# A change to a kernel

A Trainium2 kernel in raw Bass. Each change is traced through the code before it is run; then its result is given, and at the end why.

## The kernel

This version passes the check below. Parts that the changes do not touch are left out, as marked.

~~~python
import math
from contextlib import ExitStack
import numpy as np
import concourse.bass as bass
from concourse import mybir
F32 = mybir.dt.float32
# ... lines 7 to 12 stand in the diff
P = 128
NB = 4
S = 256
D = 256
DC = 128
NT = NB * S // P
TOK = NB * S
KD = D // P
HALF = TOK // 2
EPS = 1e-5
MASKED = -1e30
def nc_constants():
    r = np.arange(P)
    ident = np.eye(P, dtype=np.float32)
    later = np.where(r[None, :] > r[:, None], np.float32(MASKED), np.float32(0))
    pick = np.zeros((P, 16), np.float32)
    for n in range(16):
        for part in range(3):
# ... lines 31 to 64 left out
def pack_inputs(inp):
# ... lines 66 to 72 left out
        for name, rows, shape in LAYOUT[stage]:
# ... lines 74 to 84 left out
    def spread(w):
        return w.reshape(2, 4, 4, 8, -1).transpose(0, 2, 1, 3, 4).reshape(w.shape)
# ... lines 87 to 133 left out
class Sig:
    def __init__(self, nc, ctx, name, step):
        self.h = ctx.enter_context(nc.semaphore("s_" + name))
        self.step, self.base, self.sent = step, 0, 0
    def tick(self):
        self.sent += self.step
        return self.h, self.step
    def __call__(self, n):
        return self.h, self.base + n * self.step
    def now(self):
        return self.h, self.sent
class Kern:
    def __init__(self, nc, ctx, dram, out):
        self.nc, self.ctx, self.dram, self.out = nc, ctx, dram, out
        self.pe, self.act, self.dve, self.pool, self.sp = nc.tensor, nc.scalar, nc.vector, nc.gpsimd, nc.sync
        self.sigs = {}
        self.ps = ctx.enter_context(nc.psum_tensor("ps", [P, 8, 512], F32))
        sb = self.buffers(ctx, "")
        self.x = sb("x_res", [P, NT, D])
        self.ctxT = sb("ctxT_sb", [P, TOK])
        self.kf = sb("kf", [P, 880])
        self.kb = sb("kb", [P, 768], BF16)
        self.ident = self.kf[:, 0:P]
        self.cos = self.kf[:, 128:144].rearrange("p (q d) -> p q d", q=2)
        self.sin = self.kf[:, 144:160].rearrange("p (q d) -> p q d", q=2)
        self.ones = self.kf[:, 160:288]
        self.rank = self.kf[:, 288:352].rearrange("p (t e) -> p t e", t=NT)
        self.identb = self.kb[:, 0:128]
        self.mask_qk = self.kb[:, 128:256]
        self.mask_kq = self.kb[:, 256:384]
        self.onesb = self.kb[:, 384:512]
# ... lines 165 to 170 stand in the diff
        return self.sigs[name]
    def barrier(self):
        self.nc.all_engine_barrier()
        for s in self.sigs.values():
            s.base = s.sent
    def buffers(self, cx, tag):
        def sb(name, shape, dt=F32):
            return cx.enter_context(self.nc.sbuf_tensor(tag + name, shape, dt))
        return sb
    def load(self, name, dst, src):
        self.sp.dma_start(dst, src).then_inc(*self.sig("ld_" + name, 16).tick())
    def loaded(self, name):
        return self.sigs["ld_" + name].now()
    def weights(self, stage, kind, dst=None, cx=None):
# ... lines 185 to 187 left out
        at, views = 0, {}
        for name, rows, shape in LAYOUT[kind]:
            n = int(np.prod(shape))
            v = t[0:rows, at:at + n]
            if len(shape) == 2:
                v = v.rearrange("p (a b) -> p a b", a=shape[0])
            views[name] = v
            at += n
        self.w[stage] = views
def start(k, cx):
    k.sel = k.buffers(cx, "")("sel", [P, 16, P], BF16)
    k.load("x", k.x[:, :, :], k.dram["x"])
    k.load("kf", k.kf[:, :], k.dram["k_f32"])
    k.weights("l0a", "l0a", cx=cx)
    k.load("ctx", k.ctxT[:, :], k.dram["ctxT"])
    k.weights("l0x", "ssm", cx=cx)
# ... lines 204 to 209 stand in the diff
    dve.memset(k.kb[:, 384:512], 1.0)
    dve.tensor_copy(k.kb[:, 512:768], k.kf[:, 624:880])
    pool.wait_ge(*k.loaded("kf"))
    pool.tensor_copy(k.sel[:, :, :], k.kf[:, 352:368].unsqueeze(2).to_broadcast([P, 16, P]))
    dve.wait_ge(*k.loaded("x"))
    k.pe.wait_ge(*k.loaded("l0a"))
class Norm:
    def __init__(self, k, cx, tag, dst, src):
        sb = k.buffers(cx, tag)
        self.k, self.dst, self.src = k, dst, src
        self.st, self.mv, self.r = sb("st", [P, NT, 6]), sb("mv", [P, NT, 2]), sb("r", [P, NT])
    def dve(self, rms, nth=1):
        k, dve, v = self.k, self.k.dve, self.k.sig("v")
        st, mv, r, dst, src = self.st, self.mv, self.r, self.dst, self.src
        ms, sq, xn = k.sig("mean_square"), k.sig("root"), k.sig("normed")
        for i in range(NT):
            dve.bn_stats(st[:, i, :], src[:, i, :]).then_inc(*v.tick())
# ... lines 227 to 239 left out
        dve.reciprocal(r[:, :], r[:, :]).then_inc(*v.tick())
# ... lines 241 to 247 left out
    def act(self, nth=1):
        self.k.act.wait_ge(*self.k.sig("mean_square")(nth))
        self.k.act.activation(self.r[:, :], self.r[:, :], ACT.Sqrt).then_inc(*self.k.sig("root").tick())
QUARTERS = ((0, 0), (0, 4), (1, 0), (1, 4))
class Turned:
    def __init__(self, k, dst, src, scale=None):
        self.k, self.dst, self.src, self.scale = k, dst, src, scale
    def pe(self, ready):
        k, tp = self.k, self.k.sig("turned")
        for g, (c, t0) in enumerate(QUARTERS):
            k.pe.wait_ge(*ready(t0 + 4))
            for j in range(4):
                last = k.pe.transpose(k.ps[:, g, j * P:(j + 1) * P], self.src[:, t0 + j, c * P:(c + 1) * P], k.ident)
            last.then_inc(*tp.tick())
# ... lines 262 to 295 left out
def project_pe(k, t, out, xT, w, bias=None):
    n = w.shape[1]
    for c in range(n):
        last = k.pe.matmul(out, xT[:, c, t * P:(t + 1) * P], w[:, c, :], start=c == 0, stop=bias is None and c == n - 1)
    if bias is not None:
        last = k.pe.matmul(out, k.ones[0:1, :], bias, start=False, stop=True)
# ... lines 302 to 305 left out
        turn = Turned(k, oT, o)
# ... lines 307 to 311 left out
        def pe():
            for t in range(NT):
                turn.wait_tile(k.pe, t)
                project_pe(k, t, k.ps[:, (4 + t) % 8, 0:D], oT, wo, bias)
        def dve():
            for t in range(NT):
                k.dve.wait_ge(*pj(t + 1))
                k.dve.tensor_tensor(acc[:, t, :], acc[:, t, :], k.ps[:, (4 + t) % 8, 0:D], ALU.add).then_inc(*v.tick())
# ... lines 320 to 322 left out
class Scan:
    def __init__(self, k, cx, tag, wname):
        sb = k.buffers(cx, tag)
        self.k, self.tag, self.wname = k, tag, wname
        self.dt, self.du, self.y = sb("dt", [P, 2, NB, S]), sb("du", [P, 2, NB, S]), sb("y", [P, 2, NB, S])
        self.An = sb("A", [P, 2, 16])
        self.bs = [sb("bst", [P, NB, S], BF16), sb("cst", [P, NB, S], BF16)]
# ... lines 330 to 335 left out
        conv, ex, u_ok = k.sig("conv"), k.sig("conv_exp"), k.sig("u_ready")
# ... lines 337 to 459 left out
    def steps(self, cx, banks):
        k, sb = self.k, self.k.buffers(cx, self.tag)
        self.b_bank, self.c_bank, self.one = banks[0], banks[-1], len(banks) == 1
        self.dA, self.dBu, self.h, self.hc = (sb(n, [P, 2, 2, S]) for n in ("dA", "dBu", "h", "hc"))
        self.b_ps, self.c_ps, self.decay = k.sig("scan_b"), k.sig("scan_c"), k.sig("scan_decay")
        self.drive, self.state, self.seen, self.summed = k.sig("scan_drive"), k.sig("scan_state"), k.sig("scan_seen"), k.sig("scan_sum")
        k.dve.memset(self.dA[:, :, :, 0:1], 0.0).then_inc(*k.sig("v").tick())
        k.act.wait_ge(*k.sig("v").now())
    def row(self, t, d):
        return t[:, d].rearrange("p b s -> p (b s)")
    def pe_b(self, i):
        k, n, hf = self.k, i // 2, i % 2
        if i:
            k.pe.wait_ge(*self.drive(2 * i))
            if self.one:
                k.pe.wait_ge(*self.seen(2 * i))
        k.pe.matmul(self.b_bank, self.sel_row(n), self.bs[0][:, 2 * hf:2 * hf + 2, :].rearrange("p b s -> p (b s)"),
                    start=True, stop=True).then_inc(*self.b_ps.tick())
    def pe_c(self, i):
        k, n, hf = self.k, i // 2, i % 2
# ... lines 480 to 487 left out
    def act(self, i):
        k, n, bb = self.k, i // 2, slice(2 * (i % 2), 2 * (i % 2) + 2)
        for d in range(2):
            if i:
                k.act.wait_ge(*self.state(2 * (i - 1) + d + 1))
            k.act.activation(self.dA[:, d, :, 1:S], self.dt[:, d, bb, 1:S], ACT.Exp, scale=self.An[:, d, n:n + 1]).then_inc(*self.decay.tick())
    def dve_drive(self, i):
        k, bb = self.k, slice(2 * (i % 2), 2 * (i % 2) + 2)
        k.dve.wait_ge(*self.b_ps(i + 1))
        for d in range(2):
            k.dve.tensor_tensor(self.row(self.dBu, d), self.du[:, d, bb].rearrange("p b s -> p (b s)"), self.b_bank, ALU.mult).then_inc(*self.drive.tick())
    def dve_scan(self, i):
        k = self.k
        for d in range(2):
            k.dve.wait_ge(*self.decay(2 * i + d + 1))
            k.dve.wait_ge(*self.drive(2 * i + d + 1))
            k.dve.tensor_tensor_scan(self.row(self.h, d), self.row(self.dA, d), self.row(self.dBu, d), 0.0, ALU.mult, ALU.add).then_inc(*self.state.tick())
# ... lines 505 to 523 left out
        gate, gated, back = k.sig("gate"), k.sig("gated"), k.sig("scan_back")
# ... lines 525 to 559 left out
def woven_attention(k, tag, q, kk, v, o, H, KV, hd, causal, scan=None):
    pe, act, dve, pool, sp, ps = k.pe, k.act, k.dve, k.pool, k.sp, k.ps
    K, NB2, NP, NG = 6 * hd, q.shape[1] // 2, H // 2, H // 4
    w0 = P if causal else S
    w1 = P if causal else S
    scale = 1.0 / math.sqrt(hd)
# ... lines 566 to 574 left out
    cleared, head_hi, head_mid, head_lo, spread = k.sig("cleared"), k.sig("head_hi"), k.sig("head_mid"), k.sig("head_lo"), k.sig("spread")
    v_ok, stacked, st_act, st_dve = k.sig("v_ready"), k.sig("stack_turned"), k.sig("stack_act"), k.sig("stack_dve")
    unit_ps, unit_max, max_turned, max_taken, max_split = k.sig("unit_ps"), k.sig("unit_max"), k.sig("max_turned"), k.sig("max_taken"), k.sig("max_split")
    rows = k.sig("max_rows", 16)
# ... lines 579 to 592 left out
                uses += [("turn", it, g) for g in turn_groups(s)]
# ... lines 594 to 598 left out
        sb = k.buffers(cx, tag)
# ... lines 600 to 606 left out
        def steps():
            for it in range(NB2 + 2):
                for s in range(NP):
                    yield it, s
# ... lines 611 to 896 left out
def small_attention(k, tag, hs, q, kk, vv, o):
    pe, act, dve, pool, sp, ps = k.pe, k.act, k.dve, k.pool, k.sp, k.ps
    hd, R, PAR, NJ, KJ, KS, NB2, causal = hs.hd, hs.R, hs.PAR, hs.NJ, hs.KJ, hs.KS, hs.NB2, hs.causal
    H, K, NO, SPO, NU, NB_ = hs.H, 3 * hs.hd, len(hs.octets), len(hs.parts), len(hs.units), 3 if hs.causal else 2
    NC = NO * SPO
    scale = 1.0 / math.sqrt(hd)
# ... lines 903 to 907 left out
    rows = k.sig("max_rows", 16)
# ... lines 909 to 934 left out
        kind, b, i = uses[place[u] - 2]
# ... lines 936 to 942 left out
    with ExitStack() as cx:
        sb = k.buffers(cx, tag)
# ... lines 945 to 1057 left out
            def high(b, is_q):
                src, st, n = (q, sq, H) if is_q else (kk, sk, KS)
                if b:
                    act.wait_ge(*turned(NT_ * b))
                    act.wait_ge(*dup_ok(2 * b))
                act.copy(st[:, :, :, 0:hd], heads_of(src, b, n)).then_inc(*hi_ok.tick())
# ... lines 1064 to 1104 left out
            def low(b, is_q):
                src, st, n, at = (q, sq, H, hd) if is_q else (kk, sk, KS, 2 * hd)
                dve.wait_ge(*hi_ok(2 * b + is_q + 1))
                dve.tensor_tensor(st[:, :, :, at:at + hd], heads_of(src, b, n), st[:, :, :, 0:hd].bitcast(F32), ALU.subtract).then_inc(*lo_ok.tick())
# ... lines 1109 to 1156 left out
        def at_pool():
            for b in range(NB2):
                for is_q in range(2):
                    st, at = (sq, 2 * hd) if is_q else (sk, hd)
                    pool.wait_ge(*hi_ok(2 * b + is_q + 1))
                    pool.tensor_copy(st[:, :, :, at:at + hd].bitcast(F32), st[:, :, :, 0:hd].bitcast(F32)).then_inc(*dup_ok.tick())
        def at_sp():
            for b in range(NB2):
                sp.wait_ge(*max_taken(b + 1))
                for par in range(PAR):
                    for r in range(2):
                        at = R * par + K + r
# ... lines 1169 to 1176 left out
def l0_attention(k, scan):
    w, v = k.w["l0a"], k.sig("v")
    pe, act, dve, pool = k.pe, k.act, k.dve, k.pool
    pj, taken, kv_taken, ones_ok = k.sig("projected"), k.sig("q_taken"), k.sig("kv_taken"), k.sig("cleared")
    with ExitStack() as cx:
        sb = k.buffers(cx, "l0a_")
# ... lines 1183 to 1185 left out
        with ExitStack() as c2:
            s2 = k.buffers(c2, "l0a_")
            xn, xT, rot = s2("xn", [P, NT, D]), s2("xT", [P, 2, TOK]), s2("rot", [P, 40, 8])
# ... lines 1189 to 1220 left out
def top2_weights(k, tag, pr, ne, cx):
    sb, dve, v = k.buffers(cx, tag), k.dve, k.sig("v")
    best, hot = [sb("m0", [P, NT]), sb("m1", [P, NT])], [sb("h0", [P, NT, 8]), sb("h1", [P, NT, 8])]
    left, key, km, tot = sb("left", [P, NT, 8]), sb("key", [P, NT, 8]), sb("km", [P, NT]), sb("tot", [P, NT])
    def bc(t):
        return t[:, :].unsqueeze(2).to_broadcast([P, NT, ne])
    src = pr
    for r in range(2):
# ... lines 1229 to 1239 left out
        if r == 0:
            dve.wait_ge(*v.now())
            dve.scalar_tensor_tensor(left[:, :, 0:ne], hot[0][:, :, 0:ne], -4.0, s, ALU.mult, ALU.add).then_inc(*v.tick())
            src = left
    dve.tensor_tensor(tot[:, :], best[0][:, :], best[1][:, :], ALU.add).then_inc(*v.tick())
    dve.wait_ge(*v.now())
    dve.reciprocal(tot[:, :], tot[:, :]).then_inc(*v.tick())
    dve.wait_ge(*v.now())
    for r in range(2):
        dve.tensor_tensor(best[r][:, :], best[r][:, :], tot[:, :], ALU.mult).then_inc(*v.tick())
    dve.wait_ge(*v.now())
    for r in range(2):
        dve.tensor_tensor(hot[r][:, :, 0:ne], hot[r][:, :, 0:ne], bc(best[r]), ALU.mult).then_inc(*v.tick())
    dve.wait_ge(*v.now())
    dve.tensor_tensor(pr[:, :, 0:ne], hot[0][:, :, 0:ne], hot[1][:, :, 0:ne], ALU.add).then_inc(*v.tick())
def l0_ffn(k, scan):
    w = k.w["l0f"]
    with ExitStack() as cx:
        sb = k.buffers(cx, "l0f_")
        h, xT = sb("h", [P, NT, D]), sb("xT", [P, 2, TOK])
        with ExitStack() as c2:
            xn = k.buffers(c2, "l0f_")("xn", [P, NT, D])
# ... lines 1262 to 1268 left out
            k.act.wait_ge(*k.loaded("l0f"))
            k.dve.wait_ge(*k.loaded("l0f"))
            at_dve()
            ln.act(1)
            rn.act(2)
            turn.act()
            turn.pe(lambda n: normed(8 + n))
            k.barrier()
# ... lines 1277 to 1285 stand in the diff
    scale = 1.0 / math.sqrt(hd)
    slab_in, out_in = [k.sig("slab0", 16), k.sig("slab1", 16)], [k.sig("out0", 16), k.sig("out1", 16)]
    proj, q_sb, k_sb, v_sb = k.sig("projected"), k.sig("q_taken"), k.sig("k_taken"), k.sig("v_ready")
    scored, peaked, weighed, inverse, normed = k.sig("scored"), k.sig("unit_max"), k.sig("weighed"), k.sig("inverse"), k.sig("out_normed")
    turned, t_act, t_dve = k.sig("stack_turned"), k.sig("stack_act"), k.sig("stack_dve")
    product, taken, out_ps, added, vc = k.sig("product"), k.sig("out_copied"), k.sig("out_ps"), k.sig("added"), k.sig("v")
# ... lines 1292 to 1310 left out
        kind, a, i = uses[place[u] - 2]
# ... lines 1312 to 1318 left out
    with ExitStack() as cx:
        sb = k.buffers(cx, "l0f_")
        slab, out_w = sb("slab", [P, 2, 896]), sb("out_w", [P, 2, 512])
        qT, kT, vt = sb("qT", [P, 2, 2, TOK]), sb("kT", [P, 2, TOK]), sb("v", [P, 2, NT, hd])
        oT, pr, pT = sb("oT", [P, 2, 2, TOK]), sb("probs", [P, 3, 2, 384]), sb("probsT", [P, 2, 2, 384])
        neg, tot = sb("neg", [P, 3, 2, 2]), sb("tot", [P, 3, 2, 2])
        def at_pe():
            def project(g, i):
# ... lines 1327 to 1330 left out
                if i < 6:
                    hf, m2 = i // 3, i % 3
                    at, n = (512, P) if m2 == 2 else (0, D)
# ... lines 1334 to 1404 left out
        def at_act():
# ... lines 1406 to 1431 left out
            def take_out(u):
                g, b, p = split(u)
                act.wait_ge(*product(u + 1))
                if u % 8 == 0 and g >= 2:
                    act.wait_ge(*out_ps(4 * (g - 1)))
                act.copy(oT[:, g % 2, p, b * S:(b + 1) * S], ring("V", u, 0)[:, 0:S]).then_inc(*taken.tick())
# ... lines 1438 to 1447 left out
        def at_dve():
# ... lines 1449 to 1470 left out
            def add(g, i):
# ... lines 1472 to 1475 left out
                dve.tensor_tensor(hv, hv, ring("O", g, i), ALU.add).then_inc(*added.tick())
# ... lines 1477 to 1488 left out
        def at_pool():
# ... lines 1490 to 1496 left out
        def at_sp():
            for g in range(NG):
                if g >= 2:
                    sp.wait_ge(*proj(7 * (g - 1)))
                sp.dma_start(slab[:, g % 2, :], k.dram["g_l0f"][g, :, 0:896]).then_inc(*slab_in[g % 2].tick())
                if g >= 2:
                    sp.wait_ge(*out_ps(4 * (g - 1)))
                sp.dma_start(out_w[:, g % 2, :], k.dram["g_l0f"][g, :, 896:1408]).then_inc(*out_in[g % 2].tick())
            for s in (slab_in[0](4), slab_in[1](4), out_in[0](4), out_in[1](4)):
                sp.wait_ge(*s)
        at_pe()
        at_act()
        at_dve()
# ... lines 1510 to 1522 stand in the diff
        def at_pe():
            turn.pe(k.sig("normed"))
# ... lines 1525 to 1530 stand in the diff
            act.wait_ge(*taken(1))
            act.activation(pr[:, :, :], pr[:, :, :], ACT.Exp).then_inc(*ex.tick())
        def at_dve():
# ... lines 1534 to 1537 left out
            dve.tensor_reduce(mx[:, :], ps, AX.X, ALU.max).then_inc(*v.tick())
            dve.wait_ge(*v.now())
            dve.tensor_tensor(pr[:, :, :], ps, bc(mx), ALU.subtract).then_inc(*taken.tick())
            dve.wait_ge(*ex(1))
            dve.tensor_reduce(sm[:, :], pr[:, :, :], AX.X, ALU.add).then_inc(*v.tick())
            dve.wait_ge(*v.now())
# ... lines 1544 to 1699 stand in the diff
    pe, act, dve, pool, ps = k.pe, k.act, k.dve, k.pool, k.ps
    pj, taken, padded, conv = k.sig("projected"), k.sig("q_taken"), k.sig("cleared"), k.sig("conv")
    turned, kv_sb, f_ps, f_sb, kern_ps, kern_sb = k.sig("turned"), k.sig("kv_taken"), k.sig("freq_ps"), k.sig("freq_sb"), k.sig("kern_ps"), k.sig("kern_sb")
    pre, prod_d, prod_p, y_ps, y_ok = k.sig("pool_chain"), k.sig("prod_dve"), k.sig("prod_pool"), k.sig("y_ps"), k.sig("y_ready")
    with ExitStack() as cx:
        sb = k.buffers(cx, "l1a_")
        dft, q, kv = sb("dft", [P, 4, 2, 256]), sb("q", [P, 2, NB, S]), sb("kv", [P, 2, NB, S])
        k.load("dft", dft[:, :, :, :].rearrange("p a b c -> p (a b c)"), k.dram["k_dft"])
        for e in (pe, act, dve):
            e.wait_ge(*k.loaded("l1a"))
        with ExitStack() as c2:
            s2 = k.buffers(c2, "l1a_")
            xn, xT = s2("xn", [P, NT, D]), s2("xT", [P, 2, TOK])
# ... lines 1713 to 1715 left out
            def at_pe():
                turn.pe(k.sig("normed"))
                turn.wait_tile(pe, 7)
                for i, (n, dst, off, d, hf) in enumerate(JOBS):
                    if i >= 8:
                        pe.wait_ge(*taken(i - 7))
# ... lines 1722 to 1724 left out
            def at_act():
                norm.act()
                turn.act()
                for i, (n, dst, off, d, hf) in enumerate(JOBS):
                    act.wait_ge(*pj(i + 1))
                    act.activation(dst[:, d, 2 * hf:2 * hf + 2, off:off + S], ps[:, (4 + i) % 8, :].rearrange("p (b s) -> p b s", s=S),
                                   ACT.Identity, bias=w["b" + n][:, d:d + 1]).then_inc(*taken.tick())
# ... lines 1732 to 1753 left out
        with ExitStack() as c2:
# ... lines 1755 to 1760 left out
            def flat(t):
                return t.rearrange("p b d -> p (b d)")
# ... lines 1763 to 1837 left out
    def __init__(self, k, M, I):
        self.k, self.M, self.I = k, M, I
    def act(self, src, slot, n):
        k = self.k
        if n >= 3:
            k.act.wait_ge(*k.sig("quant_done")(n - 2))
        k.act.activation(self.I[:, slot, :], src, ACT.Square).then_inc(*k.sig("quant_sq").tick())
# ... lines 1845 to 1891 left out
    def at_pool():
        for i in range(C + 1):
            if i < C and not mine(i):
                quant.pool_mid(i % 3, i)
            if i:
                quant.pool_out(col(w8, i - 1), (i - 1) % 3, i - 1)
# ... lines 1898 to 1901 left out
    pe, act, dve, pool, ps = k.pe, k.act, k.dve, k.pool, k.ps
# ... lines 1903 to 1905 left out
    af_ok, done, down, o_sb, added = k.sig("act_f32"), k.sig("quant_done"), k.sig("down"), k.sig("out_copied"), k.sig("added")
    with ExitStack() as cx:
        sb = k.buffers(cx, "l1f_")
        raw = sb("raw", [P, 6144])
# ... lines 1910 to 1972 left out
            def take_out(t):
                act.wait_ge(*down(t + 1))
                if t >= 2:
                    act.wait_ge(*added(t - 1))
                act.copy(ob[:, t % 2, :], ps[:, 6 + t % 2, 0:D]).then_inc(*o_sb.tick())
# ... lines 1978 to 2013 left out
        def at_pool():
            for n in range(N + 1):
                if n:
                    if not mine(n - 1):
                        quant.pool_mid((n - 1) % 3, n - 1)
                    quant.pool_out(act8[:, (n - 1) // 8, (n - 1) % 8, :], (n - 1) % 3, n - 1)
# ... lines 2020 to 2031 left out
    pe, act, dve, pool, ps = k.pe, k.act, k.dve, k.pool, k.ps
# ... lines 2033 to 2035 left out
        sb = k.buffers(cx, "l2a_")
# ... lines 2037 to 2090 left out
            def at_pool():
                pool.memset(vv[:, :, :, :], 1.0).then_inc(*ones_ok.tick())
# ... lines 2093 to 2106 left out
    pe, act, dve, pool, sp, ps = k.pe, k.act, k.dve, k.pool, k.sp, k.ps
    hd, H, N = 128, 16, NB * 16
    scale = 1.0 / math.sqrt(hd)
# ... lines 2110 to 2114 left out
    p_ps, p_sb, product, o_sb, out_ps, added = k.sig("turned"), k.sig("probs_taken"), k.sig("product"), k.sig("out_copied"), k.sig("out_ps"), k.sig("added")
# ... lines 2116 to 2129 left out
        kind, b, i = uses[place[u] - 2]
# ... lines 2131 to 2136 left out
        return kt_sb(8 * b + i + 1) if kind == "turn" else vo_sb(i + 1)
    with ExitStack() as cx:
        sb = k.buffers(cx, "l2x_")
        xT, wk, wq, wvo = sb("xT", [P, 2, TOK]), sb("wk", [P, 2048]), sb("wq", [P, 2, 2048]), sb("wvo", [P, H, D])
# ... lines 2141 to 2156 left out
        rs, gg, mx, neg = sb("rs", [P, 2, 2, 2, H]), sb("gg", [P, 1]), sb("mx", [P, 3, 2]), sb("neg", [P, 3, 2])
        tot, rc = sb("tot", [P, 3, 2]), sb("rc", [P, 3, 2])
        pr, pT, oT = sb("probs", [P, 3, 2, S]), sb("pT", [P, 2, 2, S]), sb("oT", [P, 2, S])
# ... lines 2160 to 2340 left out
                dve.tensor_scalar(KT[b % 2][:, 2 * i:2 * i + 2, :].rearrange("p h s -> p (h s)"), bank("turn", b, i), gg[:, 0:1], None, ALU.mult).then_inc(*kt_sb.tick())
# ... lines 2342 to 2401 left out
    pe, act, dve, pool, sp, ps, v = k.pe, k.act, k.dve, k.pool, k.sp, k.ps, k.sig("v")
# ... lines 2403 to 2406 left out
        sb = k.buffers(cx, "l2f_")
        h, xT = sb("h", [P, NT, D]), sb("xT", [P, 2, TOK])
# ... lines 2409 to 2477 left out
        pr, cw = sb("pr", [P, NT, 8]), sb("cw", [P, NT, 8])
# ... lines 2479 to 2482 left out
    pe, act, dve, ps = k.pe, k.act, k.dve, k.ps
    pj, ex = k.sig("projected"), k.sig("router_exp")
    with ExitStack() as cx:
        xn = k.buffers(cx, "l2f_")("xn2", [P, NT, D])
        norm, turn = Norm(k, cx, "l2f_rn2", xn, h), Turned(k, xT, xn, w["ln2"])
# ... lines 2488 to 2514 left out
    pe, act, dve, pool, sp, ps, v = k.pe, k.act, k.dve, k.pool, k.sp, k.ps, k.sig("v")
    NE = 8
    ew_in = [k.sig("slab0", 16), k.sig("slab1", 16)]
    up1, up3, ex, gated, hidden, down, added = k.sig("up1"), k.sig("up3"), k.sig("relu"), k.sig("gated"), k.sig("g_hi"), k.sig("down"), k.sig("added")
    with ExitStack() as cx:
        sb = k.buffers(cx, "l2f_")
# ... lines 2521 to 2596 left out
    pe, act, dve, pool, ps = k.pe, k.act, k.dve, k.pool, k.ps
    pj, q_sb, ones_ok = k.sig("projected"), k.sig("q_taken"), k.sig("cleared")
    with ExitStack() as cx:
        sb = k.buffers(cx, "l3a_")
# ... lines 2601 to 2634 left out
    pe, act, dve, ps = k.pe, k.act, k.dve, k.ps
    pj, qk_sb, e_ps, neg, ex, prob = k.sig("projected"), k.sig("q_taken"), k.sig("scored"), k.sig("unit_max"), k.sig("weighed"), k.sig("prob_sums")
    p_ps, p_act, p_dve, o_ps = k.sig("stack_turned"), k.sig("stack_act"), k.sig("stack_dve"), k.sig("out_ps")
    with ExitStack() as cx:
        sb = k.buffers(cx, "l3x_")
        xn, xT, qk = sb("xn", [P, NT, D]), sb("xT", [P, 2, TOK]), sb("qk", [P, 2, TOK])
        at, aT, mx, sm = sb("at", [P, NT, D]), sb("aT", [P, 2, TOK]), sb("mx", [P, NT]), sb("sm", [P, NT])
        norm, turn = Norm(k, cx, "l3x_", xn, k.x), Turned(k, xT, xn)
# ... lines 2643 to 2705 left out
    pe, act, dve, pool, ps, v = k.pe, k.act, k.dve, k.pool, k.ps, k.sig("v")
    up1, up3, g_sb, ex, plus, gated, hidden = k.sig("up1"), k.sig("up3"), k.sig("g_taken"), k.sig("gelu"), k.sig("relu"), k.sig("gated"), k.sig("g_hi")
    scale_ps, down, added = k.sig("low_ps"), k.sig("down"), k.sig("added")
    NW, F = 4608, 6
    with ExitStack() as cx:
        sb = k.buffers(cx, "l3f_")
        raw = sb("raw", [P, 4876])
        k.weights("l3f", "l3f", raw)
        w = k.w["l3f"]
        w8, xT, hT = sb("w8", [P, NW]), sb("xT", [P, 2, TOK]), sb("hT", [P, 6, TOK])
# ... lines 2716 to 2745 left out
            def downward(t):
                pe.wait_ge(*hidden(F * (t // 4 + 1)))
                if t >= 2:
                    pe.wait_ge(*added(t - 1))
                for f in range(F):
                    last = pe.matmul(ps[:, 6 + t % 2, 0:D], hT[:, f, t * P:(t + 1) * P], wd[:, f, :], start=f == 0, stop=f == F - 1)
                last.then_inc(*down.tick())
# ... lines 2753 to 2795 left out
def store(k):
    done = k.sig("stored", 16)
    k.sp.dma_start(k.out, k.x[:, :, :]).then_inc(*done.tick())
    k.sp.wait_ge(*done.now())
# ... lines 2800 to 2838 left out
~~~

## The check

Each version is built for the chip and then run in the instruction-level simulator with its race detector on. The run must end, and the outputs must be finite and agree with the reference within bounds. A version can fail by a data race, a semaphore race, a deadlock, NaN or inf, wrong values, a read of memory that it has not written, or a refusal by the build. The simulator fills memory that was never written with NaN and refuses most reads of bytes that still belong to an earlier tile.

## Change 1, to the kernel above

~~~diff
--- before.py
+++ after.py
@@ -7,6 +7,7 @@
 F32R = mybir.dt.float32r
 BF16 = mybir.dt.bfloat16
 U32 = mybir.dt.uint32
+I32 = mybir.dt.int32
 ALU = mybir.AluOpType
 ACT = mybir.ActivationFunctionType
 AX = mybir.AxisListType
@@ -165,6 +166,7 @@
         self.ident_swap = self.kb[:, 512:640]
         self.mask_swap = self.kb[:, 640:768]
         self.w = {}
+        self.scratch = {n: nc.dram_tensor("scratch_" + n, (NBLK * BLOCK, D), F32, kind="Internal").ap() for n in ("rows", "results")}
     def sig(self, name, step=1):
         if name not in self.sigs:
             self.sigs[name] = Sig(self.nc, self.ctx, name, step)
@@ -204,6 +206,10 @@
     k.weights("l1x", "ssm", cx=cx)
     k.weights("l0f", "l0f", cx=cx)
     dve, pool = k.dve, k.pool
+    zero, zeroed = k.buffers(cx, "")("zero", [P, D]), k.sig("zeroed")
+    pool.memset(zero[:, :], 0.0).then_inc(*zeroed.tick())
+    k.sp.wait_ge(*zeroed.now())
+    k.load("clear", k.scratch["rows"].rearrange("(q p) d -> p q d", p=P), zero[:, :].unsqueeze(1).to_broadcast([P, NBLK * BLOCK // P, D]))
     dve.wait_ge(*k.loaded("kf"))
     dve.tensor_copy(k.kb[:, 0:128], k.ident)
     dve.tensor_copy(k.kb[:, 128:384], k.kf[:, 368:624])
@@ -1277,9 +1283,9 @@
         scan.prepare()
         l0f_attention(k, h, xT)
         with ExitStack() as c2:
-            pr = k.buffers(c2, "l0f_")("pr", [P, NT, 8])
-            l0f_router(k, h, xT, pr)
-            l0f_experts(k, scan, h, xT, pr)
+            xn, slots = k.buffers(c2, "l0f_")("xn2", [P, NT, D]), Slots(k, c2)
+            l0f_router(k, h, xT, xn, slots)
+            l0f_experts(k, scan, h, xn, slots)
 def l0f_attention(k, h, xT):
     pe, act, dve, pool, sp, ps = k.pe, k.act, k.dve, k.pool, k.sp, k.ps
     hd, NG, N = 64, 8, 64
@@ -1510,13 +1516,89 @@
         at_pool()
         at_sp()
         k.barrier()
-def l0f_router(k, h, xT, pr):
+BLOCK, NBLK = 256, 15
+class Slots:
+    def __init__(self, k, cx):
+        sb = k.buffers(cx, "l0f_")
+        self.k = k
+        self.hot, self.weight = [sb("hot0", [P, NT, 8]), sb("hot1", [P, NT, 8])], [sb("w0", [P, NT]), sb("w1", [P, NT])]
+        self.slot, self.expert = sb("slot", [P, 2, NT], U32), sb("expert", [P, NBLK], I32)
+        self.before, self.again, self.limit, self.block = sb("before", [P, P]), sb("again", [P, 8, NT]), sb("limit", [P, 4]), sb("block", [P, NBLK])
+        self.s = {n: sb("s_" + n, shape) for n, shape in (("left", [P, NT, 8]), ("key", [P, NT, 8]), ("km", [P, NT]), ("tot", [P, NT]),
+                  ("cnt", [P, 8, NT]), ("inc", [P, 8, NT]), ("exc", [P, 8, NT]), ("over", [P, 8, 4]), ("blocks", [P, 8]), ("end", [P, 8]),
+                  ("base", [P, 8]), ("at", [P, 8, NT]), ("pick", [P, NT, 8]), ("sl", [P, 2, NT]), ("past", [P, NBLK, 8]), ("ex", [P, NBLK]))}
+    def pool_constants(self):
+        pool, made = self.k.pool, self.k.sig("tables")
+        pool.memset(self.again[:, :, :], 1.0).then_inc(*made.tick())
+        for i in range(4):
+            pool.memset(self.limit[:, i:i + 1], 256.0 * i)
+        for j in range(NBLK):
+            last = pool.memset(self.block[:, j:j + 1], float(j))
+        last.then_inc(*made.tick())
+        pool.wait_ge(*made(1))
+        pool.memset(self.again[:, :, 0:1], 0.0).then_inc(*made.tick())
+    def pe(self):
+        k, s = self.k, self.s
+        pe, counted, ranked = k.pe, k.sig("counted"), k.sig("ranked")
+        flat = lambda t: t[:, :, :].rearrange("p e t -> p (e t)")
+        pe.wait_ge(*counted(1))
+        pe.matmul(k.ps[:, 5, 0:64], self.before[:, :], flat(s["cnt"]), start=True, stop=False)
+        pe.matmul(k.ps[:, 5, 0:64], k.ones, flat(s["exc"]), start=False, stop=True)
+        pe.matmul(k.ps[:, 6, 0:8], k.ones, s["inc"][:, :, NT - 1], start=True, stop=True).then_inc(*ranked.tick())
+    def dve(self, pr):
+        k, s, dve, v = self.k, self.s, self.k.dve, self.k.sig("v")
+        counted, ranked, sorted_ = k.sig("counted"), k.sig("ranked"), k.sig("sorted")
+        best, hot = self.weight, self.hot
+        def bc(t):
+            return t[:, :].unsqueeze(2).to_broadcast([P, NT, 8])
+        def step(op):
+            op.then_inc(*v.tick())
+            dve.wait_ge(*v.now())
+        dve.tensor_scalar(self.before[:, :], k.kf[:, 368:496], 0.0, None, ALU.is_lt)
+        src = pr
+        for r in range(2):
+            dve.wait_ge(*v.now())
+            step(dve.tensor_reduce(best[r][:, :], src[:, :, :], AX.X, ALU.max))
+            step(dve.tensor_tensor(s["key"][:, :, :], src[:, :, :], bc(best[r]), ALU.is_equal))
+            step(dve.tensor_tensor(s["key"][:, :, :], s["key"][:, :, :], k.rank, ALU.mult))
+            step(dve.tensor_reduce(s["km"][:, :], s["key"][:, :, :], AX.X, ALU.max))
+            step(dve.tensor_tensor(hot[r][:, :, :], s["key"][:, :, :], bc(s["km"]), ALU.is_equal))
+            if r == 0:
+                step(dve.scalar_tensor_tensor(s["left"][:, :, :], hot[0][:, :, :], -4.0, src[:, :, :], ALU.mult, ALU.add))
+                src = s["left"]
+        step(dve.tensor_tensor(s["cnt"][:, :, :].rearrange("p e t -> p t e"), hot[0][:, :, :], hot[1][:, :, :], ALU.add))
+        dve.wait_ge(*k.sig("tables")(3))
+        flat = lambda t: t[:, :, :].rearrange("p e t -> p (e t)")
+        step(dve.tensor_tensor_scan(flat(s["inc"]), flat(self.again), flat(s["cnt"]), 0.0, ALU.mult, ALU.add))
+        dve.tensor_tensor(s["exc"][:, :, :], s["inc"][:, :, :], s["cnt"][:, :, :], ALU.subtract).then_inc(*counted.tick())
+        step(dve.tensor_tensor(s["tot"][:, :], best[0][:, :], best[1][:, :], ALU.add))
+        step(dve.reciprocal(s["tot"][:, :], s["tot"][:, :]))
+        for r in range(2):
+            dve.tensor_tensor(best[r][:, :], best[r][:, :], s["tot"][:, :], ALU.mult)
+        dve.wait_ge(*ranked(1))
+        step(dve.tensor_tensor(s["over"][:, :, :], k.ps[:, 6, 0:8].unsqueeze(2).to_broadcast([P, 8, 4]),
+                               self.limit[:, :].unsqueeze(1).to_broadcast([P, 8, 4]), ALU.is_gt))
+        step(dve.tensor_reduce(s["blocks"][:, :], s["over"][:, :, :], AX.X, ALU.add))
+        step(dve.tensor_tensor_scan(s["end"][:, :], k.ones[:, 0:8], s["blocks"][:, :], 0.0, ALU.mult, ALU.add))
+        step(dve.tensor_tensor(s["base"][:, :], s["end"][:, :], s["blocks"][:, :], ALU.subtract))
+        step(dve.scalar_tensor_tensor(s["at"][:, :, :], s["base"][:, :].unsqueeze(2).to_broadcast([P, 8, NT]), float(BLOCK),
+                                      k.ps[:, 5, 0:64].rearrange("p (e t) -> p e t", e=8), ALU.mult, ALU.add))
+        for r in range(2):
+            step(dve.tensor_tensor(s["pick"][:, :, :], hot[r][:, :, :], s["at"][:, :, :].rearrange("p e t -> p t e"), ALU.mult))
+            step(dve.tensor_reduce(s["sl"][:, r, :], s["pick"][:, :, :], AX.X, ALU.add))
+        dve.tensor_copy(self.slot[:, :, :], s["sl"][:, :, :]).then_inc(*sorted_.tick())
+        step(dve.tensor_tensor(s["past"][:, :, :], s["end"][:, :].unsqueeze(1).to_broadcast([P, NBLK, 8]),
+                               self.block[:, :].unsqueeze(2).to_broadcast([P, NBLK, 8]), ALU.is_le))
+        step(dve.tensor_reduce(s["ex"][:, :], s["past"][:, :, :], AX.X, ALU.add))
+        step(dve.tensor_scalar(s["ex"][:, :], s["ex"][:, :], 7.0, None, ALU.min))
+        dve.tensor_copy(self.expert[:, :], s["ex"][:, :]).then_inc(*sorted_.tick())
+def l0f_router(k, h, xT, xn, slots):
     w, v = k.w["l0f"], k.sig("v")
     pe, act, dve = k.pe, k.act, k.dve
     pj, taken, ex = k.sig("projected"), k.sig("q_taken"), k.sig("router_exp")
     with ExitStack() as cx:
         sb = k.buffers(cx, "l0f_")
-        xn, mx, sm = sb("xn2", [P, NT, D]), sb("mx", [P, NT]), sb("sm", [P, NT])
+        pr, mx, sm = sb("pr", [P, NT, 8]), sb("mx", [P, NT]), sb("sm", [P, NT])
         norm, turn = Norm(k, cx, "l0f_rn2", xn, h), Turned(k, xT, xn, w["ln2"])
         def bc(t):
             return t[:, :].unsqueeze(2).to_broadcast([P, NT, 8])
@@ -1525,6 +1607,7 @@
             turn.wait_tile(pe, 7)
             for t in range(NT):
                 project_pe(k, t, k.ps[:, 4, t * 8:(t + 1) * 8], xT, w["gw"])
+            slots.pe()
         def at_act():
             norm.act()
             turn.act()
@@ -1544,156 +1627,212 @@
             dve.reciprocal(sm[:, :], sm[:, :]).then_inc(*v.tick())
             dve.wait_ge(*v.now())
             dve.tensor_tensor(pr[:, :, :], pr[:, :, :], bc(sm), ALU.mult).then_inc(*v.tick())
-            top2_weights(k, "l0f_t2", pr, 8, cx)
+            slots.dve(pr)
         at_pe()
         at_act()
         at_dve()
+        slots.pool_constants()
         k.barrier()
-def l0f_experts(k, scan, h, xT, pr):
+def l0f_experts(k, scan, h, xn, slots):
+    w = k.w["l0f"]
     pe, act, dve, pool, sp, ps = k.pe, k.act, k.dve, k.pool, k.sp, k.ps
-    NS, W = 32, 1536
-    raw_in = [k.sig("slab0", 16), k.sig("slab1", 16)]
-    x_hi, x_lo, w_hi, w_lo = k.sig("x_hi"), k.sig("x_lo"), k.sig("w_hi"), k.sig("w_lo")
-    up1, up3, relu, gated, g_hi, g_lo = k.sig("up1"), k.sig("up3"), k.sig("relu"), k.sig("gated"), k.sig("g_hi"), k.sig("g_lo")
-    down, added = k.sig("down"), k.sig("added")
+    NS, W, AHEAD = 4 * NBLK, 1536, 4
+    raw_in = [k.sig(f"slab{i}", 16) for i in range(4)]
+    rows_in = [k.sig("out0", 16), k.sig("out1", 16)]
+    spread, stored, fetched = k.sig("rows_spread", 16), [k.sig("blk0", 16), k.sig("blk1", 16)], k.sig("rows_fetched", 16)
+    x_ps, x_hi, x_lo, w_hi, w_lo = k.sig("x_ps"), k.sig("x_hi"), k.sig("x_lo"), k.sig("w_hi"), k.sig("w_lo")
+    up1, up3, relu, gated = k.sig("up1"), k.sig("up3"), k.sig("relu"), k.sig("gated")
+    down, taken, added = k.sig("down"), k.sig("out_copied"), k.sig("added")
+    xs, ys = k.scratch["rows"], k.scratch["results"]
+    def block_rows(t, j):
+        return t[j * BLOCK:(j + 1) * BLOCK, :].rearrange("(q p) d -> p q d", p=P)
+    def scan_at(n):
+        i = n // 2 + AHEAD
+        return i if n % 2 == 0 and i < 32 else None
     with ExitStack() as cx:
         sb = k.buffers(cx, "l0f_")
-        xh, xl = sb("xh", [P, 2, TOK], F32R), sb("xl", [P, 2, TOK], F32R)
-        raw, wh, wl = sb("raw", [P, 2, W]), sb("wh", [P, 2, W], F32R), sb("wl", [P, 2, W], F32R)
-        gh, gl = sb("gh", [P, 2, 2, HALF], F32R), sb("gl", [P, 2, 2, HALF], F32R)
-        rl, gf = sb("rl", [P, 2, HALF]), sb("gf", [P, 2, HALF])
-        scan.steps(cx, [ps[:, 6, :], ps[:, 7, :]])
-        def part(t, buf, at, c):
-            return t[:, buf, at:at + 512].rearrange("p (c n) -> p c n", c=2)[:, c, :]
+        xb, yb = sb("xb", [P, 2, 2, D]), sb("yb", [P, 2, 2, D])
+        xh, xl = sb("xh", [P, 2, 2, BLOCK], F32R), sb("xl", [P, 2, 2, BLOCK], F32R)
+        raw, wh, wl = sb("raw", [P, 4, W]), sb("wh", [P, 2, 1024], F32R), sb("wl", [P, 2, 1024], F32R)
+        rl, gf = sb("rl", [P, 2, 512]), sb("gf", [P, 3, 512])
+        scan.steps(cx, [ps[:, 7, :]])
+        def part(t, n, at, c):
+            return t[:, n % 2, at:at + 512].rearrange("p (c n) -> p c n", c=2)[:, c, :]
         def at_pe():
-            def up(s, hf):
-                buf, r = s % 2, slice(hf * HALF, (hf + 1) * HALF)
-                if hf == 0:
-                    pe.wait_ge(*w_lo(s + 1))
-                for f in range(2):
-                    n = (2 * s + hf) * 2 + f
-                    for i, (at, ready, free) in enumerate(((0, up1, relu), (512, up3, gated))):
-                        bank = ps[:, (2 * n + i) % 4, :]
-                        if n >= 2:
-                            pe.wait_ge(*free(n - 1))
+            def turn(j):
+                pe.wait_ge(*rows_in[j % 2](j // 2 + 1))
+                if j:
+                    pe.wait_ge(*x_lo(2 * j))
+                for c in range(2):
+                    for q in range(2):
+                        last = pe.transpose(ps[:, 6, c * BLOCK + q * P:c * BLOCK + (q + 1) * P], xb[:, j % 2, q, c * P:(c + 1) * P], k.ident)
+                last.then_inc(*x_ps.tick())
+            def up(n):
+                j = n // 4
+                if n % 4 == 0:
+                    pe.wait_ge(*x_lo(2 * j + 2))
+                pe.wait_ge(*w_lo(n + 1))
+                for i, (at, ready, free) in enumerate(((0, up1, relu), (512, up3, gated))):
+                    bank = ps[:, (2 * n + i) % 4, :]
+                    if n >= 2:
+                        pe.wait_ge(*free(n - 1))
+                    for f in range(2):
+                        out, fs = bank[:, f * BLOCK:(f + 1) * BLOCK], slice(f * P, (f + 1) * P)
                         for c in range(2):
-                            hi, lo = part(wh, buf, at, c)[:, f * P:(f + 1) * P], part(wl, buf, at, c)[:, f * P:(f + 1) * P]
-                            pe.matmul(bank, hi, xh[:, c, r], start=c == 0, stop=False)
-                            pe.matmul(bank, hi, xl[:, c, r], start=False, stop=False)
-                            last = pe.matmul(bank, lo, xh[:, c, r], start=False, stop=c == 1)
-                        last.then_inc(*ready.tick())
-            def downward(s, hf):
-                buf = s % 2
-                pe.wait_ge(*g_lo(2 * (2 * s + hf) + 2))
-                for t in range(4):
-                    n = (2 * s + hf) * 2 + t // 2
-                    out = ps[:, 4 + n % 2, t % 2 * D:(t % 2 + 1) * D]
-                    if t % 2 == 0 and n >= 2:
-                        pe.wait_ge(*added(2 * (n - 1)))
+                            hi, lo = part(wh, n, at, c)[:, fs], part(wl, n, at, c)[:, fs]
+                            pe.matmul(out, hi, xh[:, j % 2, c, :], start=c == 0, stop=False)
+                            pe.matmul(out, hi, xl[:, j % 2, c, :], start=False, stop=False)
+                            last = pe.matmul(out, lo, xh[:, j % 2, c, :], start=False, stop=c == 1)
+                    last.then_inc(*ready.tick())
+            def downward(n):
+                j, s = n // 4, n % 4
+                pe.wait_ge(*gated(n + 1))
+                if s == 0 and j >= 2:
+                    pe.wait_ge(*taken(j - 1))
+                for q in range(2):
                     for f in range(2):
-                        hi, lo = gh[:, hf, f, t * P:(t + 1) * P], gl[:, hf, f, t * P:(t + 1) * P]
-                        pe.matmul(out, hi, part(wh, buf, 1024, f), start=f == 0, stop=False)
-                        pe.matmul(out, hi, part(wl, buf, 1024, f), start=False, stop=False)
-                        last = pe.matmul(out, lo, part(wh, buf, 1024, f), start=False, stop=f == 1)
-                    if t % 2:
-                        last.then_inc(*down.tick())
-            pe.wait_ge(*x_lo(2))
-            for s in range(NS):
-                scan.pe_b(s)
-                scan.pe_c(s)
-                up(s, 0)
-                if s:
-                    downward(s - 1, 1)
-                up(s, 1)
-                downward(s, 0)
-            downward(NS - 1, 1)
+                        last = pe.matmul(ps[:, 4 + j % 2, q * D:(q + 1) * D], gf[:, n % 3, f * BLOCK + q * P:f * BLOCK + (q + 1) * P],
+                                         raw[:, n % 4, 1024 + f * D:1024 + (f + 1) * D], start=s == 0 and q == 0 and f == 0, stop=s == 3 and q == 1 and f == 1)
+                last.then_inc(*down.tick())
+            for i in range(AHEAD):
+                scan.pe_b(i)
+                scan.pe_c(i)
+            turn(0)
+            for n in range(NS):
+                if scan_at(n):
+                    scan.pe_b(scan_at(n))
+                up(n)
+                if scan_at(n):
+                    scan.pe_c(scan_at(n))
+                if n:
+                    downward(n - 1)
+                if n % 4 == 1 and n // 4 + 1 < NBLK:
+                    turn(n // 4 + 1)
+            downward(NS - 1)
         def at_act():
-            def cut(s):
-                act.wait_ge(*raw_in[s % 2](s // 2 + 1))
-                if s >= 2:
-                    act.wait_ge(*down(4 * (s - 1)))
-                act.copy(wh[:, s % 2, :], raw[:, s % 2, :]).then_inc(*w_hi.tick())
-            def high(n):
-                act.wait_ge(*gated(n + 1))
-                if n >= 4:
-                    act.wait_ge(*down(2 * (n // 2 - 1)))
-                act.copy(gh[:, n // 2 % 2, n % 2, :], gf[:, n % 2, :]).then_inc(*g_hi.tick())
-            for c in range(2):
-                act.copy(xh[:, c, :], xT[:, c, :]).then_inc(*x_hi.tick())
+            def cut(n):
+                act.wait_ge(*raw_in[n % 4](n // 4 + 1))
+                if n >= 2:
+                    act.wait_ge(*up3(n - 1))
+                act.copy(wh[:, n % 2, :], raw[:, n % 4, 0:1024]).then_inc(*w_hi.tick())
+            def take_rows(j):
+                act.wait_ge(*x_ps(j + 1))
+                if j >= 2:
+                    act.wait_ge(*up3(4 * (j - 1)))
+                for c in range(2):
+                    act.activation(xh[:, j % 2, c, :], ps[:, 6, c * BLOCK:(c + 1) * BLOCK], ACT.Identity, scale=w["ln2"][:, c:c + 1]).then_inc(*x_hi.tick())
+            def take_out(j):
+                act.wait_ge(*down(4 * j + 4))
+                if j >= 2:
+                    act.wait_ge(*stored[j % 2](j // 2))
+                act.copy(yb[:, j % 2, :, :].rearrange("p q d -> p (q d)"), ps[:, 4 + j % 2, :]).then_inc(*taken.tick())
+            for i in range(AHEAD):
+                scan.act(i)
             cut(0)
-            for s in range(NS):
-                scan.act(s)
-                for i in range(4):
-                    n = 4 * s + i
-                    act.wait_ge(*up1(n + 1))
-                    if n >= 2:
-                        act.wait_ge(*gated(n - 1))
-                    act.activation(rl[:, n % 2, :], ps[:, (2 * n) % 4, :], ACT.Relu).then_inc(*relu.tick())
-                    if n:
-                        high(n - 1)
-                    if i == 1 and s + 1 < NS:
-                        cut(s + 1)
-            high(4 * NS - 1)
+            take_rows(0)
+            for n in range(NS):
+                if n + 1 < NS:
+                    cut(n + 1)
+                if scan_at(n):
+                    scan.act(scan_at(n))
+                act.wait_ge(*up1(n + 1))
+                if n >= 2:
+                    act.wait_ge(*gated(n - 1))
+                act.activation(rl[:, n % 2, :], ps[:, (2 * n) % 4, :], ACT.Relu).then_inc(*relu.tick())
+                if n % 4 == 1 and n // 4 + 1 < NBLK:
+                    take_rows(n // 4 + 1)
+                if n % 4 == 1 and n >= 4:
+                    take_out(n // 4 - 1)
+            take_out(NBLK - 1)
         def at_dve():
+            def low_rows(j):
+                dve.wait_ge(*x_hi(2 * j + 2))
+                for c in range(2):
+                    dve.scalar_tensor_tensor(xl[:, j % 2, c, :], ps[:, 6, c * BLOCK:(c + 1) * BLOCK], w["ln2"][:, c:c + 1],
+                                             xh[:, j % 2, c, :].bitcast(F32), ALU.mult, ALU.subtract).then_inc(*x_lo.tick())
             def gate(n):
                 dve.wait_ge(*up3(n + 1))
                 dve.wait_ge(*relu(n + 1))
+                if n >= 3:
+                    dve.wait_ge(*down(n - 2))
+                dve.tensor_tensor(gf[:, n % 3, :], rl[:, n % 2, :], ps[:, (2 * n + 1) % 4, :], ALU.mult).then_inc(*gated.tick())
+            for i in range(AHEAD):
+                scan.dve_drive(i)
+                scan.dve_scan(i)
+                scan.dve_seen(i)
+            low_rows(0)
+            for n in range(NS):
+                i, was = scan_at(n), scan_at(n - 1) if n else None
+                if i:
+                    scan.dve_drive(i)
+                if was:
+                    scan.dve_seen(was)
+                gate(n)
+                if i:
+                    scan.dve_scan(i)
+                if n % 4 == 1 and n // 4 + 1 < NBLK:
+                    low_rows(n // 4 + 1)
+        def at_pool():
+            pool.wait_ge(*k.loaded("clear"))
+            for r in range(2):
+                for t in range(NT):
+                    pool.indirect_dma_start(xs, bass.IndirectOffsetOnAxis(slots.slot[:, r, t:t + 1], 0), xn[:, t, :], None).then_inc(*spread.tick())
+            for i in range(AHEAD):
+                scan.pool(i)
+            for n in range(NS):
+                pool.wait_ge(*w_hi(n + 1))
                 if n >= 2:
-                    dve.wait_ge(*g_lo(n - 1))
-                dve.tensor_tensor(gf[:, n % 2, :], rl[:, n % 2, :], ps[:, (2 * n + 1) % 4, :], ALU.mult).then_inc(*gated.tick())
-            def low(n):
-                dve.wait_ge(*g_hi(n + 1))
-                dve.tensor_tensor(gl[:, n // 2 % 2, n % 2, :], gf[:, n % 2, :], gh[:, n // 2 % 2, n % 2, :].bitcast(F32), ALU.subtract).then_inc(*g_lo.tick())
-            def accumulate(s, hf):
-                e = s // 4
-                for t in range(4):
-                    n = (2 * s + hf) * 2 + t // 2
-                    to = h[:, hf * 4 + t, :]
-                    dve.wait_ge(*down(n + 1))
-                    if s:
-                        dve.wait_ge(*added(4 * (2 * (s - 1) + hf) + t + 1))
-                    dve.scalar_tensor_tensor(to, ps[:, 4 + n % 2, t % 2 * D:(t % 2 + 1) * D], pr[:, hf * 4 + t, e:e + 1], to,
-                                             ALU.mult, ALU.add).then_inc(*added.tick())
-            for c in range(2):
-                dve.wait_ge(*x_hi(c + 1))
-                dve.tensor_tensor(xl[:, c, :], xT[:, c, :], xh[:, c, :].bitcast(F32), ALU.subtract).then_inc(*x_lo.tick())
-            for s in range(NS):
-                scan.dve_drive(s)
-                for i in range(4):
-                    n = 4 * s + i
-                    gate(n)
-                    if n:
-                        low(n - 1)
-                    if i == 0 and s:
-                        accumulate(s - 1, 0)
-                    if i == 0:
-                        scan.dve_scan(s)
-                    if i == 2 and s:
-                        accumulate(s - 1, 1)
-                    if i == 2:
-                        scan.dve_seen(s)
-            low(4 * NS - 1)
-            accumulate(NS - 1, 0)
-            accumulate(NS - 1, 1)
-            dve.wait_ge(*added(8 * NS))
-            dve.tensor_tensor(k.x[:, :, :], k.x[:, :, :], h[:, :, :], ALU.add)
-        def at_pool():
-            for s in range(NS):
-                pool.wait_ge(*w_hi(s + 1))
-                pool.tensor_tensor(wl[:, s % 2, :], raw[:, s % 2, :], wh[:, s % 2, :].bitcast(F32), ALU.subtract).then_inc(*w_lo.tick())
-                if s:
-                    scan.pool(s - 1)
-            scan.pool(NS - 1)
+                    pool.wait_ge(*up3(n - 1))
+                pool.tensor_tensor(wl[:, n % 2, :], raw[:, n % 4, 0:1024], wh[:, n % 2, :].bitcast(F32), ALU.subtract).then_inc(*w_lo.tick())
+                if n and scan_at(n - 1):
+                    scan.pool(scan_at(n - 1))
         def at_sp():
-            for s in range(NS):
-                if s >= 2:
-                    sp.wait_ge(*w_lo(s - 1))
-                sp.dma_start(raw[:, s % 2, :], k.dram["e_l0f"][s]).then_inc(*raw_in[s % 2].tick())
+            def load_rows(j):
+                if j >= 2:
+                    sp.wait_ge(*x_ps(j - 1))
+                sp.dma_start(xb[:, j % 2, :, :], block_rows(xs, j)).then_inc(*rows_in[j % 2].tick())
+            def load_slab(n, e):
+                if n >= 4:
+                    sp.wait_ge(*down(n - 3))
+                sp.dma_start(raw[:, n % 4, :], k.dram["e_l0f"][bass.ds(e * 4 + n % 4, 1), :, :].rearrange("o p n -> p (o n)")).then_inc(*raw_in[n % 4].tick())
+            def store(j):
+                sp.wait_ge(*taken(j + 1))
+                sp.dma_start(block_rows(ys, j), yb[:, j % 2, :, :]).then_inc(*stored[j % 2].tick())
+            for n in range(NS + 3):
+                if n < NS:
+                    if n % 4 == 0:
+                        e = sp.value_load(slots.expert[0:1, n // 4:n // 4 + 1], min_val=0, max_val=7)
+                    load_slab(n, e)
+                if n == 1:
+                    sp.wait_ge(*spread(2 * NT))
+                    load_rows(0)
+                if n % 4 == 3 and n // 4 + 1 < NBLK:
+                    load_rows(n // 4 + 1)
+                if n >= 10 and (n - 10) % 4 == 0:
+                    store((n - 10) // 4)
+            store(NBLK - 1)
+            for s in stored:
+                sp.wait_ge(*s.now())
         at_pe()
         at_act()
         at_dve()
         at_pool()
         at_sp()
+        k.barrier()
+    with ExitStack() as cx:
+        yg = k.buffers(cx, "l0f_")("yg", [P, 2, NT, D])
+        for t in range(NT):
+            for r in range(2):
+                pool.indirect_dma_start(yg[:, r, t, :], None, ys, bass.IndirectOffsetOnAxis(slots.slot[:, r, t:t + 1], 0)).then_inc(*fetched.tick())
+        for t in range(NT):
+            for r in range(2):
+                if r == 0:
+                    dve.wait_ge(*fetched(2 * NT))
+                else:
+                    dve.wait_ge(*added(2 * t + 1))
+                dve.scalar_tensor_tensor(h[:, t, :], yg[:, r, t, :], slots.weight[r][:, t:t + 1], h[:, t, :], ALU.mult, ALU.add).then_inc(*added.tick())
+        dve.wait_ge(*added(2 * NT))
+        dve.tensor_tensor(k.x[:, :, :], k.x[:, :, :], h[:, :, :], ALU.add)
         k.barrier()
 def l1_attention(k):
     w, v = k.w["l1a"], k.sig("v")
~~~

### Trace

1. The hunks, in order.
- Header: adds `I32`.
- `Kern`: two Internal DRAM tensors `rows` and `results`, each (15*256, 256) F32.
- `start`: SBUF `zero` [P,256], signal `zeroed`, and a DMA clearing `rows` under `ld_clear`.
- `l0_ffn`: `xn2` and `Slots` now live in `c2`, while `pr` moves into the router.
- `Slots`: routing buffers, signals `tables`, `counted`, `ranked`, `sorted`, and PSUM banks 5 and 6.
- Router: calls `slots.pe`, `slots.dve` and `slots.pool_constants`; `top2_weights` goes.
- Experts: 60 slab steps over 15 blocks. `raw` gets four slots, `wh/wl` two and `gf` three. Banks 0-3 serve up, 4-5 down, 6 the turn, 7 the scan. SP loads a register expert.
- Tail: gather into `yg`, then weighted adds into `h`.

2. Is 15 blocks enough? 1024 tokens times 2 gives 2048 rows. The sum of ceil(c/256) over 8 experts is at most 8+7 = 15. One expert holds at most 1024 rows, so `limit` 0, 256, 512, 768 gives at most 4 blocks. Both bounds hold.

3. Are the slot numbers unique? `again` is 1 except at t=0 of each expert, so the scan restarts per expert. `exc = inc - cnt`. The first matmul sums `cnt` over earlier partitions of the same t; `k.ones` times `exc` adds all earlier t. Adding `base*256` makes slots distinct. `before` needs column > row negative in `kf[:, 368:496]`. `later` is built that way and that range feeds `mask_qk`, but the packing line is left out. Distinct slots also respect the DMA warning about repeated scatter indices.

4. Who orders the routing operands?
- `step` increments `v` and waits after each dependent operation.
- `before` has no increment of its own. It precedes the `exc` operation that ticks `counted(1)`. The Trainium skill's PSUM page calls the VectorE queue strict FIFO, and intermediate `v` waits pass before `exc`.
- Pool ticks `made` 1, 2, 3: first memset, last block memset, then the zero column after `made(1)`. DVE waits `tables(3)`. The `limit` memsets sit between ticks 1 and 2 on one queue, and their reader comes much later, behind `ranked(1)`.
- `slots.pe` waits `counted(1)`, so `cnt`, `inc` and `exc` are ready. Bank 5 has one start and one accumulate; bank 6 is separate. The turns use banks 0-3 and the logits bank 4.

5. Does the expert table match? `ex[j]` counts experts with `end <= j`, capped at 7, so spare blocks take expert 7 on zero rows. `e * 4 + n % 4` is at most 31, and the old loop read 32 slabs. `value_load` comes after the router's barrier. Whether 15 loads fit the SP registers cannot be read off the printed lines.

6. DRAM order. `zero` is waited through `zeroed`, then the clear writes all 3840 rows. Pool waits `loaded("clear")` before the first scatter. The 16 scatters share `rows_spread`; SP waits `spread(16)`, the full 256, so no partial count is used. They have no order among themselves, but by step 3 their rows are disjoint. A detector that counted the whole tensor as each scatter's destination would object; the printed lines cannot settle that. `store(j)` writes separate blocks. SP waits both `stored` totals before the barrier, so the gather reads written rows.

7. SP ring by hand.
- `load_slab(4)` waits `down(1)`, slab 0's last reader. `downward(0)` follows `gated(1)`, hence `up3(1)`, `w_lo(1)` and `w_hi(1)`, so ACT, Pool and PE have finished.
- `load_slab(59)` waits `down(56)`, which is `downward(55)`, the same slot 3.
- `load_rows(2)` at n=7 waits `x_ps(1)`, the turn that read slot 0.
- Stores fall at n=10, 14, ..., 62 for j=0..13; `range(63)` includes 62, and `store(14)` follows.
- One DMA at a time is outstanding per `raw_in`, `rows_in` and `stored` signal, since each reuse waits on a consumer of the previous one. The skill's warning about a shared in-flight semaphore is met.

8. Expert operands.
- `cut(2)` and Pool's n=2 wait `up3(1)`; `up(0)` itself waited `w_lo(1)`.
- `up(2)` waits `relu(1)` and `gated(1)`, the readers of banks 0 and 1.
- `gate(3)` waits `down(1)`, the reader of `gf` slot 0.
- `take_rows(2)` waits `up3(4)`: block 0's last up is n=3, tick 4. `low_rows(2)` follows `x_hi(6)`, so ACT and DVE do not read bank 6 together. `turn(2)` waits `x_lo(4)`.
- `downward(8)` starts bank 4 again and waits `taken(1)`.
- `take_out(2)` waits `down(12)` and `stored[0](1)`, which frees `yb` slot 0.

9. Do the two halves of bank 4 lose sums? Only s=0, q=0, f=0 has start. Does q=1 then add old data? That start cleared the bits of the whole 2 KiB bank, as the Trainium skill's PSUM page states, so q=1 first overwrites and later adds. In `up`, f=1's start clears the bank's bits, but f=0 has already finished and its data stay. Both halves come out right.

10. Scan coverage and cycles. `scan_at` gives 4 at n=0 through 31 at n=54; with the four ahead that is all 32. DVE's `seen` and Pool run at n+1, the last at 55.
Take n=10, i=9. `pe_b(9)` needs `seen(18)`, done by DVE at iteration 9 from `pe_c(8)` issued at PE iteration 8. `up(10)` follows. `pe_c(9)` can rely on DVE's drive at the start of iteration 10, behind `gate(9)`, already fed by `up(9)`. ACT's decay 9 precedes relu 10 and waits the state from iteration 8.
The bodies of `pe_c`, `dve_seen` and `pool` are left out, but `pe_b` has an explicit `one` branch.

11. Could stores and slabs lock? `take_out(2)` at ACT n=13 needs `store(0)`, at SP n=10, behind `load_slab(10)` and `down(7)`, PE n=7. `store(0)` needs `take_out(0)` at ACT n=5. Every dependency points backwards. `turn(1)` at PE n=1, `take_rows(1)` and `low_rows(1)` precede `up(4)`.

12. Space in the expert scope. Old arrays: 16384+36864+16384+8192 = 77824, plus `pr` 256. New arrays: 8192+8192+24576+16384+4096+6144 = 67584, plus `xn2` 8192, `Slots` about 4230 and `zero` 1024, near 81030. Growth is about 3 KB; the full total cannot be formed. About a dozen new signals are added, and that total is unseen too.

13. Values and the tail. Scattered `xn` is the normed row without `ln2`; ACT and DVE apply `w["ln2"]` after the turn, matching `Turned(..., w["ln2"])`. The up product keeps hi/lo; down uses plain fp32. `weight[r]` is best over their sum. The adds wait `fetched(16)` and then `added(2t+1)`, and `k.x` waits `added(16)`. Nothing is skipped.

14. No fault was found. The riskiest access is the run of unordered scatters into `xs`, closed by disjoint slots and `sp.wait_ge(*spread(2 * NT))`. What remains is a conservative race report there, or an unseen build limit. A pass is forecast.

Verdict before the run: it passes the check (chance of passing: 69 in 100).

### Result

The version passed the check. It also gave the right result on a Trainium2 chip.

## Why change 1 passed

A near version produced NaN or inf:

~~~text
NonfiniteError: scratch_rows has 57856 nan elements, 88.28125%
~~~

From that version to this one:

~~~diff
--- before.py
+++ after.py
@@ -207,4 +207,8 @@
     k.weights("l0f", "l0f", cx=cx)
     dve, pool = k.dve, k.pool
+    zero, zeroed = k.buffers(cx, "")("zero", [P, D]), k.sig("zeroed")
+    pool.memset(zero[:, :], 0.0).then_inc(*zeroed.tick())
+    k.sp.wait_ge(*zeroed.now())
+    k.load("clear", k.scratch["rows"].rearrange("(q p) d -> p q d", p=P), zero[:, :].unsqueeze(1).to_broadcast([P, NBLK * BLOCK // P, D]))
     dve.wait_ge(*k.loaded("kf"))
     dve.tensor_copy(k.kb[:, 0:128], k.ident)
@@ -1743,6 +1747,6 @@
         def at_dve():
             def low_rows(j):
+                dve.wait_ge(*x_hi(2 * j + 2))
                 for c in range(2):
-                    dve.wait_ge(*x_hi(2 * j + c + 1))
                     dve.scalar_tensor_tensor(xl[:, j % 2, c, :], ps[:, 6, c * BLOCK:(c + 1) * BLOCK], w["ln2"][:, c:c + 1],
                                              xh[:, j % 2, c, :].bitcast(F32), ALU.mult, ALU.subtract).then_inc(*x_lo.tick())
@@ -1770,4 +1774,5 @@
                     low_rows(n // 4 + 1)
         def at_pool():
+            pool.wait_ge(*k.loaded("clear"))
             for r in range(2):
                 for t in range(NT):
~~~

The routing writes only 2·1024 = 2048 of the 3840 rows of `scratch_rows`. Each expert's slots start on a 256-row block, so a part-filled block keeps rows that no scatter names. `load_rows` nevertheless reads all 256 rows of every block. Those bytes have one other writer, the `clear` load from `zero`. `k.sp.wait_ge(*zeroed.now())` puts the memset before it. `pool.wait_ge(*k.loaded("clear"))` puts its completion before the first scatter, so late zeros cannot overwrite routed rows. `sp.wait_ge(*spread(2 * NT))` puts all sixteen scatters before the first `load_rows`.

The near version has neither the clear nor Pool's wait on it. It also differs in `low_rows`, where DVE waits `x_hi(2 * j + c + 1)` before each half. That line writes nothing to `scratch_rows`, so it cannot make this NaN. Its message counts 57856 NaN elements as 88.28125%, so the access covered 65536 elements, exactly one 256 by 256 block. 57856 / 256 = 226 rows were never written and 30 were. That fits a `load_rows` of a part-filled block. The message names no instruction, but `load_rows` is the only printed reader of `scratch_rows`. The deciding rule is the checker's: memory never written holds NaN. The message confirms it.

The clear without Pool's wait was not run. Nor was the chip's behaviour with uncleared padding rows. The passing version gave the right result on a chip.

The trace in hindsight. The forecast was right. Step 6 decided it: "the clear writes all 3840 rows" and Pool waits for it before the first scatter. Step 5 put spare blocks "on zero rows", but no step said that part-filled blocks also read padding rows, which is where the near version broke. The recounted figures hold: 15 blocks, 67584 bytes, `down(56)`, `seen(18)`, `stored[0](1)`. The pass settles the doubts of steps 5, 6, 12 and 14: register loads, a conservative race report on the scatters, space and signals. Steps 3 and 10 leaned on left-out lines, the packing of `kf` and the bodies of `pe_c`, `dve_seen` and `pool`.

To carry over. When a change scatters rows into padded blocks of a scratch tensor and then reads whole blocks, count the rows written against the rows read. Check that something fills the difference, ordered before both the scatters and the reads.
